# A change to a kernel

A Trainium2 kernel in raw Bass. Each change is traced through the code before it is run; then its result is given, and at the end why.

## The inputs

From the reference program:

~~~python
kernel_name = 'mk_decoder_postln_d2_seqx_r8_daa6f8'
~~~

The reference program's inputs, by name, type and shape:

~~~text
x: float32 [64, 64, 128]
ctx_1024: float32 [64, 64, 128]
mask_BxS2_bk0: bool [64, 64]
L0_attn_Wq: float32 [128, 128]
L0_attn_bq: float32 [128]
L0_attn_Wk: float32 [128, 128]
L0_attn_bk: float32 [128]
L0_attn_Wv: float32 [128, 128]
L0_attn_bv: float32 [128]
L0_attn_Wo: float32 [128, 128]
L0_attn_bo: float32 [128]
L0_attn_rel_bias: float32 [16, 257]
L0_xattn_Wq: float32 [128, 128]
L0_xattn_Wk: float32 [128, 128]
L0_xattn_Wv: float32 [128, 128]
L0_xattn_Wo: float32 [128, 128]
L0_ffn_Ws1: float32 [128, 64]
L0_ffn_Ws2: float32 [64, 128]
L0_ffn_W1: float32 [8, 128, 64]
L0_ffn_W2: float32 [8, 64, 128]
L0_ffn_Wr: float32 [128, 8]
L1_attn_proj_mat: float32 [8, 128]
L1_attn_Wq: float32 [128, 128]
L1_attn_bq: float32 [128]
L1_attn_Wk: float32 [128, 128]
L1_attn_bk: float32 [128]
L1_attn_Wv: float32 [128, 128]
L1_attn_bv: float32 [128]
L1_attn_Wo: float32 [128, 128]
L1_attn_bo: float32 [128]
L1_xattn_g1: float32 [128]
L1_xattn_b1: float32 [128]
L1_xattn_g2: float32 [128]
L1_xattn_b2: float32 [128]
L1_xattn_Wq: float32 [128, 1024]
L1_xattn_Wkv: float32 [128, 2048]
L1_xattn_Wout: float32 [1024, 128]
L1_ffn_norm1_w: float32 [128]
L1_ffn_w1: float32 [512, 128]
L1_ffn_act_scale: float32 [1]
L1_ffn_act_bias: float32 [1]
L1_ffn_norm2_w: float32 [512]
L1_ffn_w2: float32 [128, 512]
~~~

## The kernel

This version passes the check below. Parts that the changes do not touch are left out, as marked.

~~~python
from contextlib import ExitStack
import numpy as np
import concourse.bass as bass
from concourse import mybir
F32 = mybir.dt.float32
BF16 = mybir.dt.bfloat16
I32 = mybir.dt.int32
ALU = mybir.AluOpType
ACT = mybir.ActivationFunctionType
AX = mybir.AxisListType
P = 128
S = 64
B = 64
H = 16
DH = 8
NT = B * S // P
# ... lines 17 to 32 left out
def columns(widths):
    at, where = 0, {}
    for name, width in widths.items():
        where[name] = (at, at + width)
        at += width
    return where, at
# ... lines 39 to 44 left out
class Chain:
    def __init__(self, eng, sem, i, per):
        self.eng, self.sem, self.at, self.n = eng, sem, Count(i, per), 0
    def __call__(self, ins):
        self.n += 1
        ins.then_inc(self.sem, 1)
        self.eng.wait_ge(self.sem, self.at(self.n))
# ... lines 52 to 66 left out
def self_and_cross_attention_phase(nc, ctx, c, name):
    sb = lambda n, shape, dt=F32: ctx.enter_context(nc.sbuf_tensor(n, shape, dt))
    sem = lambda n: c["sem"](n)
    w, k = c["w"], c["const"]
    stream, moments, rstd, ps = c["stream"], c["moments"], c["rstd"], c["psum"]
# ... lines 72 to 78 left out
    EARLY, LATE = slice(0, 24), slice(24, NT)
# ... lines 80 to 93 left out
    a = {n: sem("a_" + n) for n in (shared + "scores softened based").split()}
    s = {n: sem("c_" + n) for n in (shared + "ctx_in0 ctx_in1 ctx_in2 staged ctx_stats ctx_measured cT_sb roped q16 qx rough").split()}
    variances, roots, inverses = sem("ac_variances"), sem("ac_roots"), sem("ac_inverses")
    with nc.Block() as block:
# ... lines 98 to 106 left out
        def _(pe):
# ... lines 108 to 128 left out
            def a_scores(n):
# ... lines 130 to 134 left out
                for b in range(2):
                    for half in range(2):
                        rows = slice(half * S, half * S + S)
# ... lines 138 to 140 left out
            def a_turn_probs(n):
# ... lines 142 to 148 left out
                for h in range(H):
                    j, rows = h // 2, slice(h % 2 * S, h % 2 * S + S)
# ... lines 151 to 184 left out
            def rough(n):
                d, t = divmod(n, 2)
                pe.wait_ge(s["kx"], n + 1)
                pe.wait_ge(s["q16"], d + 1)
                if n >= 1:
                    pe.wait_ge(s["tops"], n)
                else:
                    pe.wait_ge(a["softened"], NT)
                for b in range(2):
                    for half in range(2):
                        rows = slice(half * S, half * S + S)
                        last = nc.tensor.matmul(ps[b * S:(b + 1) * S, half, :], QT16[rows, d % DUOS, t * P + b * S:t * P + (b + 1) * S],
                                                KX[rows, n % 2, b, :, :], start=True, stop=True)
                last.then_inc(s["rough"], 1)
            def scores(n):
# ... lines 200 to 206 left out
                for b in range(2):
                    for e in range(2):
                        for half in range(2):
                            rows = slice(half * S, half * S + S)
# ... lines 211 to 250 left out
            for n in range(NT):
# ... lines 252 to 262 left out
                if n == NT - 2:
                    rough(0)
# ... lines 265 to 277 left out
            rough(1)
            for n in range(NT):
# ... lines 280 to 287 left out
                if n + 2 < NT:
                    rough(n + 2)
# ... lines 290 to 303 left out
        def _(act):
            def a_columns_of(d):
# ... lines 306 to 309 left out
                nc.scalar.copy(A["xT"][:, :], ps[:, IN, 0:W]).then_inc(a["xT_sb"], 1)
# ... lines 311 to 318 left out
            def columns_of(d):
# ... lines 320 to 323 left out
                nc.scalar.copy(C["xT"][:, :], ps[:, IN, 0:W]).then_inc(s["xT_sb"], 1)
                nc.scalar.copy(cT[:, :], ps[:, IN, W:2 * W]).then_inc(s["cT_sb"], 1)
            def queries_cast(d):
                act.wait_ge(s["proj_sb"], 2 * d + 2)
                if d >= DUOS:
                    act.wait_ge(s["rough"], 2 * (d - DUOS) + 2)
                nc.scalar.copy(QT16[:, d % DUOS, :], QT[:, d % DUOS, :]).then_inc(s["q16"], 1)
# ... lines 331 to 345 left out
            def turned_out(n, s, of):
# ... lines 347 to 349 left out
                nc.scalar.copy(of["aoT"][:, n % 2, :], ps[:, PV, 256:256 + P]).then_inc(s["aoT_sb"], 1)
# ... lines 351 to 393 left out
        def _(dve):
            def a_values(d):
# ... lines 396 to 398 left out
                for par in range(2):
                    rows = slice(par * S, par * S + S)
# ... lines 401 to 441 left out
            def values(d):
# ... lines 443 to 445 left out
                for par in range(2):
                    rows = slice(par * S, par * S + S)
# ... lines 448 to 450 left out
            def row_tops(n):
                dve.wait_ge(s["rough"], n + 1)
# ... lines 453 to 580 left out
        def _(pool):
# ... lines 582 to 604 left out
            def keys(n):
                d, t = divmod(n, 2)
                pool.wait_ge(s["proj_sb"], 2 * d + 2)
                if n >= 2:
                    pool.wait_ge(s["rough"], n - 1)
# ... lines 610 to 621 left out
def experts_and_fourier_phase(nc, ctx, c, name):
    sb = lambda n, shape, dt=F32: ctx.enter_context(nc.sbuf_tensor(f"{name}_{n}", shape, dt))
    s = {n: c["sem"](f"{name}_{n}") for n in (
        "consts lifted staged based xT_ps xT_sb k_ps k_sb v_ps v_sb q_ps q_sb z_ps reduced rounded wrapped feats kv_ps kv_sb kvT_ps kvT_sb o_ps o_sb "
        "y_ps kept steps out_read mats_in ab_ps ab_sb mask_in ctx_in var root scales var2 root2 masked latents latent_steps0 latent_steps1").split()}
    e = {n: c["sem"](f"e_{n}") for n in (
        "staged xT_ps xT_sb logits_ps logits_read gap expgap router_steps barred up relued hidden lowered out_read measured "
        "variances roots inverses").split()}
    w, ps = c["w"], c["psum"]
# ... lines 631 to 666 left out
    EARLY, LATE = slice(0, (G - 2) * T), slice((G - 2) * T, NT)
# ... lines 668 to 670 left out
    logits, best, chosen = (room[:, at:at + T * E].rearrange("p (t e) -> p t e", e=E) for at in (3072, 3104, 3136))
# ... lines 672 to 689 left out
    lat, cx, keep, drop = c["l_lat"], c["l_cx"], c["l_keep"], c["l_drop"]
# ... lines 691 to 695 left out
    with nc.Block() as block:
# ... lines 697 to 703 left out
        def _(pe):
# ... lines 705 to 770 left out
            def angles(N):
# ... lines 772 to 783 left out
                for q in range(2):
                    out = ps[:, 2 * (N % 2) + q, :]
                    rows = slice(S * q, S * q + S)
# ... lines 787 to 814 left out
            def latent_products(r):
# ... lines 816 to 821 left out
                for h in range(8 * (r % 2), 8 * (r % 2) + 8):
                    par = h % 2
                    rows = slice(par * S, par * S + S)
                    at = (h % 8 // 2) * P
                    last = nc.tensor.matmul(ps[:, 6 + par, at:at + P], mats[rows, of, h // 2, :], mats[rows, of + 1, h // 2, :],
# ... lines 827 to 841 left out
            def outputs(g, q):
# ... lines 843 to 847 left out
                for pair in range(T // 2):
                    toks = slice(pair * 2 * P, (pair + 1) * 2 * P)
# ... lines 850 to 855 left out
            def combine(g):
# ... lines 857 to 859 left out
                for t in range(T):
                    for q in range(Q4):
                        for half in range(2):
                            at = ((t % 2 * 2 + half) * Q4 + q) * P
                            toks = slice(t * P + half * S, t * P + half * S + S)
                            last = nc.tensor.matmul(ps[half * S:half * S + S, 6, t * P:(t + 1) * P], oT[:, q, toks], w("f_wo")[:, at:at + P],
# ... lines 866 to 918 left out
        def _(act):
# ... lines 920 to 922 left out
            def e_columns_of(g):
# ... lines 924 to 927 left out
                nc.scalar.copy(e_xT[:, g % 2, :], ps[:, XT, :]).then_inc(e["xT_sb"], 1)
# ... lines 929 to 942 left out
            def columns_of(g):
                act.wait_ge(s["xT_ps"], g + 1)
                nc.scalar.copy(xT[:, :], ps[:, x_bank(g), :]).then_inc(s["xT_sb"], 1)
# ... lines 946 to 971 left out
            def keep_kv(g, pair):
# ... lines 973 to 975 left out
                nc.scalar.copy(kvs[:, :, :, :], ps[:, 4:6, :].rearrange("p a (b e m) -> p (a b) e m", b=2, e=2)).then_inc(s["kv_sb"], 1)
            def keep_o(g, q):
# ... lines 978 to 980 left out
                nc.scalar.copy(oT[:, q, :], ps[:, 4 + q % 2, :]).then_inc(s["o_sb"], 1)
            def keep_products(r):
                act.wait_ge(s["ab_ps"], r + 1)
                for par in range(2):
                    heads = slice(8 * (r % 2) + par, 8 * (r % 2) + 8, 2)
                    out = (c["l_A"] if r < 2 else c["l_N"])[:, heads, :]
                    nc.scalar.activation(out, ps[:, 6 + par, :].rearrange("p (h d) -> p h d", d=P), ACT.Copy,
                                         scale=0.125 if r < 2 else 1.0).then_inc(s["ab_sb"], 1)
            def keep_turned(g, pair):
                act.wait_ge(s["kvT_ps"], 2 * g + pair + 1)
                nc.scalar.copy(kvm[:, pair, :, :, :], ps[:, 6:8, :].rearrange("p a (b e m) -> p (a b) e m", b=2, e=2)).then_inc(s["kvT_sb"], 1)
# ... lines 992 to 1044 left out
        def _(dve):
# ... lines 1046 to 1102 left out
            def values(g):
                dve.wait_ge(s["v_ps"], g + 1)
                for n in range(4):
                    odd, b = divmod(n, 2)
                    half = slice(b * S, (b + 1) * S)
# ... lines 1108 to 1134 left out
            def residual(g):
# ... lines 1136 to 1142 left out
                last.then_inc(s["steps"], 1)
                dve.wait_ge(s["steps"], g + 1)
# ... lines 1145 to 1147 left out
            def variances():
                dve.wait_ge(s["mask_in"], 16)
                nc.vector.tensor_scalar(keep[:, :], c["l_mask"][:, 0:NT], 1.0, None, ALU.mult)
# ... lines 1151 to 1230 left out
                            keys(g + 1)
                            values(g + 1)
                        if n == KEYS + 7:
                            queries(g + 1)
                if g >= 1 and n == 4:
                    residual(g - 1)
        @block.gpsimd
        def _(pool):
            nc.gpsimd.tensor_tensor(projX[:, :, :], w("f_proj").unsqueeze(1).to_broadcast([P, H, M]),
                                    c["const"]("headmask").unsqueeze(2).to_broadcast([P, H, M]), ALU.mult).then_inc(s["consts"], 1)
            for g in range(G):
                if g >= 1:
                    pool.wait_ge(s["xT_ps"], g)
                    pool.wait_ge(s["based"], g)
                if (g + 1) * T > LATE.start:
                    pool.wait_ge(e["inverses"], 3)
                if g >= 1:
                    for t in range(T):
                        tile = g * T + t
                        last = nc.gpsimd.tensor_scalar(xs[:, t, :], c["stream"][:, tile, :], c["moments"][:, tile, 0:1],
                                                       c["rstd"][:, tile:tile + 1], ALU.subtract, ALU.mult)
                    last.then_inc(s["staged"], 1)
                pool.wait_ge(s["staged"], g + 1)
                nc.gpsimd.tensor_tensor(c["stream"][:, g * T:(g + 1) * T, :], xs[:, :, :],
                                        w("f_bo").unsqueeze(1).to_broadcast([P, T, P]), ALU.add).then_inc(s["based"], 1)
            pool.wait_ge(s["latents"], 1)
            nc.gpsimd.tensor_tensor(gx[:, 1, :, :], cx[:, :, :], wide(w("l_g1")), ALU.mult).then_inc(s["latent_steps1"], 1)
            pool.wait_ge(s["latent_steps1"], 1)
            nc.gpsimd.tensor_tensor(cx[:, :, :], gx[:, 1, :, :], wide(w("l_b1")), ALU.add).then_inc(s["latent_steps1"], 1)
            pool.wait_ge(s["latent_steps1"], 2)
            pool.wait_ge(s["masked"], 1)
            nc.gpsimd.tensor_tensor(gx[:, 1, :, :], cx[:, :, :], first_two(keep), ALU.mult).then_inc(s["latent_steps1"], 1)
            pool.wait_ge(s["latent_steps1"], 3)
            pool.wait_ge(s["latent_steps0"], 4)
            nc.gpsimd.tensor_tensor(cx[:, :, :], gx[:, 0, :, :], gx[:, 1, :, :], ALU.add)
def latents_bitlinear_phase(nc, ctx, c, name, out):
    sb = lambda n, shape, dt=F32: ctx.enter_context(nc.sbuf_tensor(f"{name}_{n}", shape, dt))
    s = {n: c["sem"](f"{name}_{n}") for n in (
# ... lines 1269 to 1275 stand in the diff
    out = out.rearrange("(n k) s d -> (k s) n d", k=2)
    QB = 4
    Q = B // QB
    TQ = 2
    HID = 512
    HC = HID // P
    MAGIC = 1.5 * 2.0 ** 23
    EPS_NORM, EPS_Q = 1e-8, 1e-5
    rstd2, rstdc, keep, drop, bias = c["l_rstd2"], c["l_rstdc"], c["l_keep"], c["l_drop"], sb("bias", [P, B])
    LATE = slice((G - 1) * T, NT)
    A, N = c["l_A"], c["l_N"]
    mask = c["l_mask"]
    mags, wscale = sb("mags", [P, 2]), sb("wscale", [P, 2])
    ones32 = sb("ones32", [P, P])
    wq, wmean, eps = sb("wq", [P, 2, HID], BF16), sb("wmean", [P, 2]), sb("eps", [P, 1])
    raw = [w("b_w1"), w("b_w2")]
    craw, lat, cx = sb("craw", [P, 2, TQ, P]), c["l_lat"], c["l_cx"]
    gx = sb("gx", [P, 2, TQ, P])
    XT, XT16 = sb("XT", [P, 3, QB, 2, S]), sb("XT16", [P, 3, QB, 2, S], BF16)
    X = sb("X", [P, 2, QB, P])
    th, th16 = sb("th", [P, 2, QB, H, S]), sb("th16", [P, 2, QB, H, S], BF16)
    top = sb("top", [P, 4, PAIRS], BF16)
    prob = sb("prob", [P, 4, 2, 512])
    recip, turned, small = sb("recip", [P, 2, 512]), sb("turned", [P, 512]), sb("small", [P, 16])
    share = sb("share", [P, 2, 2, 2, 512])
    px = sb("px", [P, 2, H, QB, S])
    yT = sb("yT", [P, TQ * P])
    stats, mom1, mom3 = sb("stats", [P, TQ, 6]), sb("mom1", [P, TQ, 2]), sb("mom3", [P, TQ, 2])
    roots = sb("roots", [P, 2, TQ])
    xn, xi, xiT = sb("xn", [P, TQ, P]), sb("xi", [P, TQ, P], BF16), sb("xiT", [P, TQ * P], BF16)
    amax, xscale, deq = sb("amax", [P, TQ]), sb("xscale", [P, TQ]), sb("deq", [P, TQ])
    r, hh, hn = sb("r", [P, TQ, HID]), sb("hh", [P, TQ, HID]), sb("hn", [P, TQ, HID])
    ss2, amax2, hscale, deq2 = sb("ss2", [P, TQ]), sb("amax2", [P, TQ]), sb("hscale", [P, TQ]), sb("deq2", [P, TQ])
    hi, hiT = sb("hi", [P, TQ, HID], BF16), sb("hiT", [P, TQ, HID], BF16)
    z3, std3, normed = sb("z3", [P, TQ, P]), sb("std3", [P, TQ]), sb("normed", [P, 2, TQ, P])
    FIRST, LAST = -9, B + 26
    RO, SC, GA, SU, YB = 0, 2, 4, 6, 7
    def job(step, first):
        n, rest = divmod(step - first, QB)
        return n if rest == 0 and 0 <= n < Q else None
    def chunk(step, first):
# ... lines 1317 to 1323 stand in the diff
            def context_in(q):
                if q >= 3:
                    sp.wait_ge(s["scaled"], q - 1)
                sp.dma_start(craw[:, q % 2, :, :], c["ctx"][:, TQ * q:TQ * q + TQ, :]).then_inc(s[f"ctx_in{q % 2}"], 16)
            def spread(p):
                sp.wait_ge(s["recip"], p + 1)
                if p >= 2:
                    sp.wait_ge(s["px_sb"], 2 * p - 2)
                for n in range(4):
                    for m in range(4):
                        sp.dma_start(share[32 * m:32 * m + 32, p % 2, n // 2, n % 2, :], recip[32 * n:32 * n + 32, p % 2, :]
                                     ).then_inc(s[f"share{n // 2}{p % 2}"], 16)
            def store(q):
                sp.wait_ge(s["normed"], q + 1)
                sp.dma_start(out[:, TQ * q:TQ * q + TQ, :], normed[:, q % 2, :, :]).then_inc(s[f"stored{q % 2}"], 16)
            context_in(1)
            context_in(2)
            for i in range(FIRST, LAST):
                if i % 2 == 0 and 0 <= i - 2 < B:
                    spread((i - 2) // 2)
                if job(i, -16) is not None and job(i, -16) >= 3:
                    context_in(job(i, -16))
                if job(i, 26) is not None:
                    store(job(i, 26))
            for n in range(2):
                sp.wait_ge(s[f"stored{n}"], 16 * Q // 2)
        @block.tensor
        def _(pe):
            def banks_free(i):
                if job(i - 1, -6) is not None:
                    pe.wait_ge(s["XT_sb"], job(i - 1, -6) + 1)
                if job(i - 1, 0) is not None:
                    pe.wait_ge(s["X_sb"], job(i - 1, 0) + 1)
                if job(i - 1, 10) is not None:
                    pe.wait_ge(s["out_read"], job(i - 1, 10) + 1)
                if job(i - 1, 15) is not None:
                    pe.wait_ge(s["r_sb"], TQ * (job(i - 1, 15) + 1))
                if job(i - 1, 21) is not None:
                    pe.wait_ge(s["hiT_sb"], TQ * (job(i - 1, 21) + 1))
            def scores(b):
                q, k = divmod(b, QB)
                if b >= 1:
                    pe.wait_ge(s["exped"], b)
                pe.wait_ge(s["th_sb"], QB * (q + 1))
                for n in range(2):
                    nc.tensor.matmul(ps[:, SC + n, :], XT[:, q % 3, k, :, :], th[:, q % 2, k, 8 * n:8 * n + 8, :], start=True, stop=False)
            def shift(b):
                pe.wait_ge(s["top"], b + 1)
                for j in range(PAIRS):
                    last = nc.tensor.matmul(ps[:, SC + j // 4, (j % 4) * P:(j % 4 + 1) * P],
                                            top[:, b % 4, j:j + 1].to_broadcast([P, P]), ident16[:, :], start=False, stop=(j % 4 == 3))
                last.then_inc(s["scores"], 1)
            def heads(q, k):
                at = heads_at(q, k)
                if q >= 1:
# ... lines 1379 to 1384 stand in the diff
                                            start=True, stop=True)
                last.then_inc(s["th_ps"], 1)
            def gather(b):
                q, k = divmod(b, QB)
                pe.wait_ge(s["X_sb"], q + 1)
# ... lines 1390 to 1400 stand in the diff
                    for n in range(2):
                        at = 32 * (2 * b + n)
                        last = nc.tensor.matmul(ps[at:at + 32, SU, :], ones32[:, 0:32], prob[:, (2 * p + b) % 4, n, :], start=True, stop=True)
                last.then_inc(s["sums"], 1)
            def columns_in(q):
                if q >= 1:
                    pe.wait_ge(s["staged"], q)
                for t in range(TQ):
                    nc.tensor.transpose(ps[:, SC + 1, t * P:(t + 1) * P], lat[:, t, :], ident)
                for t in range(TQ):
                    last = nc.tensor.transpose(ps[:, SC + 1, 256 + t * P:256 + (t + 1) * P], cx[:, t, :], ident)
                last.then_inc(s["latT_ps"], 1)
            def keys_back(q):
                pe.wait_ge(s["XT_sb"], q + 1)
                for b in range(QB):
                    last = nc.tensor.transpose(ps[:, SC, b * P:(b + 1) * P], XT[:, q % 3, b, :, :], ident)
                last.then_inc(s["X_ps"], 1)
            def combine(q, k):
                if q == 0 and k == 0:
                    pe.wait_ge(s["wsteps"], 1)
                if k == 0:
                    pe.wait_ge(s["px_sb"], QB * q + QB)
                    if q >= 1:
                        pe.wait_ge(s["yT_sb"], q)
                for h in range(QB * k, QB * k + QB):
                    last = nc.tensor.matmul(ps[:, YB, 0:256], N[:, h, :], px[:, q % 2, h, :, :], start=(h == 0), stop=(h == H - 1))
                if k == QB - 1:
                    last.then_inc(s["y_ps"], 1)
            def turn_back(q):
                pe.wait_ge(s["yT_sb"], q + 1)
                for t in range(TQ):
                    last = nc.tensor.transpose(ps[:, SC, t * P:(t + 1) * P], yT[:, t * P:(t + 1) * P], ident)
                last.then_inc(s["yt_ps"], 1)
# ... lines 1434 to 1439 stand in the diff
                                            XT16[:, q % 3, k, :, :], start=True, stop=True)
                last.then_inc(s["rough"], 1)
            def tokens_turned(q):
                pe.wait_ge(s["x_ready"], q + 1)
                for t in range(TQ):
                    last = nc.tensor.matmul(ps[:, SU, t * P:(t + 1) * P], xi[:, t, :], ident16[:, :], start=True, stop=True)
                last.then_inc(s["x_ps"], 1)
            def hidden(q):
                pe.wait_ge(s["xiT_sb"], q + 1)
                if q == 0:
                    pe.wait_ge(s["wsteps"], 5)
                for t in range(TQ):
                    nc.tensor.matmul(ps[:, SC + t, :], xiT[:, t * P:(t + 1) * P], wq[:, 0, :], start=True, stop=True).then_inc(s["h_ps"], 1)
            def hidden_turned(q):
                pe.wait_ge(s["q_ready"], q + 1)
                for t in range(TQ):
                    for n in range(HC):
                        last = nc.tensor.matmul(ps[:, SC + t, n * P:(n + 1) * P], hi[:, t, n * P:(n + 1) * P], ident16[:, :],
                                                start=True, stop=True)
                    last.then_inc(s["q_ps"], 1)
            def down(q):
                pe.wait_ge(s["hiT_sb"], TQ * (q + 1))
                for t in range(TQ):
                    for n in range(HC):
                        last = nc.tensor.matmul(ps[:, SU, t * P:(t + 1) * P], hiT[:, t, n * P:(n + 1) * P], wq[:, 1, n * P:(n + 1) * P],
# ... lines 1465 to 1477 stand in the diff
                if job(i, 13) is not None:
                    pairs = min(max(0, (i - 2) // 2 + 1), B // 2)
                    pe.wait_ge(s["sums_read"], pairs)
                    tokens_turned(job(i, 13))
                if 0 <= i - 2 < B:
                    gather(i - 2)
                if i % 2 == 1 and 0 <= i < B:
                    if job(i, 13) is not None:
                        pe.wait_ge(s["xiT_sb"], job(i, 13) + 1)
                    if job(i - 1, 22) is not None:
                        pe.wait_ge(s["d_read"], job(i - 1, 22) + 1)
                    sums((i - 1) // 2)
                if 0 <= i < B:
                    pe.wait_ge(s["exped"], i + 1)
                if job(i, -6) is not None:
                    columns_in(job(i, -6))
                if job(i, 0) is not None:
                    keys_back(job(i, 0))
                if job(i, 10) is not None:
                    turn_back(job(i, 10))
                if job(i, 15) is not None:
                    hidden(job(i, 15))
                if job(i, 21) is not None:
                    hidden_turned(job(i, 21))
                if job(i, 22) is not None:
                    pe.wait_ge(s["sums_read"], min(i // 2, B // 2))
                    if job(i - 1, 13) is not None or job(i - 9, 13) is not None:
                        pe.wait_ge(s["xiT_sb"], min(Q, (i - 13) // QB + 1))
                    down(job(i, 22))
# ... lines 1507 to 1513 stand in the diff
                    rough(i + 1)
        @block.scalar
        def _(act):
            def exponent(b):
                act.wait_ge(s["scores"], b + 1)
                if b == 0:
                    act.wait_ge(s["masked"], 1)
                if b >= 4:
                    act.wait_ge(s["px_ps"], b - 3)
                    act.wait_ge(s["sums"], b // 2 - 1)
                nc.scalar.activation(prob[:, b % 4, :, :], ps[:, SC:SC + 2, :], ACT.Exp, bias=bias[:, b:b + 1]).then_inc(s["exped"], 1)
# ... lines 1525 to 1532 stand in the diff
                               ps[:, at:at + 2, :].rearrange("p a (h b s) -> p (a h) b s", h=2, b=QB)).then_inc(s["th_sb"], 1)
            def keep_columns(q):
                act.wait_ge(s["latT_ps"], q + 1)
                nc.scalar.copy(XT[:, q % 3, :, 1, :], ps[:, SC + 1, 0:256].rearrange("p (b s) -> p b s", s=S))
                nc.scalar.copy(XT[:, q % 3, :, 0, :], ps[:, SC + 1, 256:512].rearrange("p (b s) -> p b s", s=S)).then_inc(s["XT_sb"], 1)
                act.wait_ge(s["XT_sb"], q + 1)
                nc.scalar.copy(XT16[:, q % 3, :, :, :], XT[:, q % 3, :, :, :]).then_inc(s["XT16"], 1)
            def keep_keys(q):
                act.wait_ge(s["X_ps"], q + 1)
                nc.scalar.copy(X[:, q % 2, :, :], ps[:, SC, :].rearrange("p (b d) -> p b d", d=P)).then_inc(s["X_sb"], 1)
            def keep_y(q):
                act.wait_ge(s["y_ps"], q + 1)
                if q >= 1:
                    act.wait_ge(s["yt_ps"], q)
                nc.scalar.copy(yT[:, :], ps[:, YB, 0:256]).then_inc(s["yT_sb"], 1)
            def tokens_turned(q):
                act.wait_ge(s["x_ps"], q + 1)
                nc.scalar.copy(xiT[:, :], ps[:, SU, 0:256]).then_inc(s["xiT_sb"], 1)
            def activate(q):
                act.wait_ge(s["deq1"], q + 1)
                if q == 0:
                    act.wait_ge(s["wsteps"], 5)
                if q >= 1:
                    act.wait_ge(s["ss2"], q)
                for t in range(TQ):
                    act.wait_ge(s["h_ps"], TQ * q + t + 1)
                    nc.scalar.activation(r[:, t, :], ps[:, SC + t, :], ACT.Relu, scale=deq[:, t:t + 1]).then_inc(s["r_sb"], 1)
                act.wait_ge(s["r_sb"], TQ * q + TQ)
                nc.scalar.activation(r[:, :, :], r[:, :, :], ACT.Square).then_inc(s["squared"], 1)
            def measure(q):
                act.wait_ge(s["hh"], q + 1)
                for t in range(TQ):
                    last = nc.scalar.activation(r[:, t, :], hh[:, t, :], ACT.Square, accum_out=ss2[:, t:t + 1])
                last.then_inc(s["ss2"], 1)
            def roots_of(q1, q2, q3):
                if q1 is not None:
                    act.wait_ge(s["var1"], q1 + 1)
                    nc.scalar.activation(roots[:, :, :], roots[:, :, :], ACT.Sqrt).then_inc(s["root1"], 1)
                if q2 is not None:
                    act.wait_ge(s["ss2"], q2 + 1)
                    nc.scalar.activation(ss2[:, :], ss2[:, :], ACT.Sqrt, bias=eps[:, :], scale=1.0 / HID).then_inc(s["root2b"], 1)
                if q3 is not None:
                    act.wait_ge(s["var3"], q3 + 1)
                    nc.scalar.activation(std3[:, :], std3[:, :], ACT.Sqrt).then_inc(s["root3"], 1)
            def hidden_turned(q):
                for t in range(TQ):
                    act.wait_ge(s["q_ps"], TQ * q + t + 1)
                    nc.scalar.copy(hiT[:, t, :], ps[:, SC + t, :]).then_inc(s["hiT_sb"], 1)
# ... lines 1581 to 1584 left out
            for i in range(FIRST, LAST):
                if 0 <= i < B:
                    exponent(i)
                q, k = chunk(i, -5)
                if q is not None:
                    keep_heads(q, k)
                if job(i, 13) is not None:
                    tokens_turned(job(i, 13))
                if i % QB == 3:
                    roots_of(job(i, 11), job(i, 19), job(i, 23))
                if job(i, -6) is not None:
                    keep_columns(job(i, -6))
                if job(i, 0) is not None:
                    keep_keys(job(i, 0))
                if job(i, 15) is not None:
                    activate(job(i, 15))
                if job(i, 21) is not None:
                    hidden_turned(job(i, 21))
                if job(i, 9) is not None:
                    keep_y(job(i, 9))
                if job(i, 18) is not None:
                    measure(job(i, 18))
        @block.vector
        def _(dve):
            count = [0]
            def step(ins):
                count[0] += 1
                ins.then_inc(s["steps"], 1)
                dve.wait_ge(s["steps"], count[0])
            def prepare(q):
                if q >= 1:
                    dve.wait_ge(s[f"ctx_in{q % 2}"], 16 * ((q + 1) // 2))
                    dve.wait_ge(s["latT_ps"], q)
                for t in range(TQ if q >= 1 else 0):
                    tile = TQ * q + t
                    nc.vector.tensor_scalar(lat[:, t, :], stream[:, tile, :], moments[:, tile, 0:1], rstd2[:, tile:tile + 1],
                                            ALU.subtract, ALU.mult)
                    nc.vector.tensor_scalar(cx[:, t, :], craw[:, q % 2, t, :], momc[:, tile, 0:1], rstdc[:, tile:tile + 1],
                                            ALU.subtract, ALU.mult)
                for t in range(TQ):
                    tile = TQ * q + t
# ... lines 1626 to 1631 stand in the diff
                    dve.wait_ge(s["scores"], b - 3)
                nc.vector.tensor_reduce(top[:, b % 4, :], ps[:, RO:RO + 2, :].rearrange("p a (j n) -> p (a j) n", n=P), AX.X, ALU.max,
                                        negate=True).then_inc(s["top"], 1)
            def invert(p):
                dve.wait_ge(s["sums"], p + 1)
                if p >= 2:
                    for n in range(2):
                        dve.wait_ge(s[f"share{n}{p % 2}"], 128 * (p // 2))
                nc.vector.transpose(turned[:, :], ps[:, SU, :]).then_inc(s["sums_read"], 1)
                dve.wait_ge(s["sums_read"], p + 1)
                step(nc.vector.reciprocal(small[:, :], turned[:, :].rearrange("p (j n) -> p j n", n=32)[:, :, 0]))
                nc.vector.transpose(recip[:, p % 2, :], small[:, :].unsqueeze(2).to_broadcast([P, 16, 32])).then_inc(s["recip"], 1)
            def divide(b):
                q, k = divmod(b, QB)
                dve.wait_ge(s["px_ps"], b + 1)
                dve.wait_ge(s[f"share{b % 2}{b // 2 % 2}"], 128 * (b // 4 + 1))
                if k == 0 and q >= 2:
                    dve.wait_ge(s["y_ps"], q - 1)
                nc.vector.tensor_tensor(px[:, q % 2, :, k, :], ps[:, GA:GA + 2, :].rearrange("p a (h s) -> p (a h) s", s=S),
                                        share[:, (b // 2) % 2, b % 2, :, :].rearrange("p a (h s) -> p (a h) s", s=S),
                                        ALU.mult).then_inc(s["px_sb"], 1)
            def residual(q):
                x = stream[:, TQ * q:TQ * q + TQ, :]
                dve.wait_ge(s["yt_ps"], q + 1)
                nc.vector.tensor_tensor(x, ps[:, SC, 0:256].rearrange("p (t d) -> p t d", d=P), x, ALU.add).then_inc(s["out_read"], 1)
            def residual_moments(q):
                dve.wait_ge(s["out_read"], q + 1)
                for t in range(TQ):
                    last = nc.vector.bn_stats(stats[:, t, :], stream[:, TQ * q + t, :])
                step(last)
                for t in range(TQ):
                    last = nc.vector.bn_aggr(mom1[:, t, :], stats[:, t, :])
                step(last)
                step(nc.vector.tensor_scalar(roots[:, 0, :], mom1[:, :, 1], LN_EPS, None, ALU.add))
                step(nc.vector.reciprocal(roots[:, 1, :], roots[:, 0, :]))
                step(nc.vector.tensor_tensor(roots[:, 1, :], roots[:, 1, :], mom1[:, :, 1], ALU.mult))
                nc.vector.tensor_scalar(roots[:, 1, :], roots[:, 1, :], EPS_NORM, None, ALU.add).then_inc(s["var1"], 1)
            def quantise(values, to, scales, biggest, inverse):
# ... lines 1670 to 1712 left out
            def down_read(q):
                dve.wait_ge(s["d_ps"], q + 1)
                if q >= 1:
                    dve.wait_ge(s["normed"], q)
                for t in range(TQ):
                    last = nc.vector.scalar_tensor_tensor(z3[:, t, :], ps[:, SU, t * P:(t + 1) * P], deq2[:, t:t + 1],
                                                          stream[:, TQ * q + t, :], ALU.mult, ALU.add)
                last.then_inc(s["d_read"], 1)
            def down_moments(q):
                dve.wait_ge(s["d_read"], q + 1)
                for t in range(TQ):
                    last = nc.vector.bn_stats(stats[:, t, :], z3[:, t, :])
                step(last)
                for t in range(TQ):
                    last = nc.vector.bn_aggr(mom3[:, t, :], stats[:, t, :])
                step(last)
                nc.vector.tensor_scalar(std3[:, :], mom3[:, :, 1], LN_EPS, None, ALU.add).then_inc(s["var3"], 1)
            def normalise(q):
                dve.wait_ge(s["root3"], q + 1)
                step(nc.vector.reciprocal(std3[:, :], std3[:, :]))
                if q >= 2:
                    dve.wait_ge(s[f"stored{q % 2}"], 16 * (q // 2))
                for t in range(TQ):
                    last = nc.vector.tensor_scalar(normed[:, q % 2, t, :], z3[:, t, :], mom3[:, t, 0:1], std3[:, t:t + 1],
                                                   ALU.subtract, ALU.mult)
                last.then_inc(s["normed"], 1)
            def late_scales():
                nc.vector.tensor_scalar(rstd[:, LATE], moments[:, LATE, 1], LN_EPS, None, ALU.add).then_inc(s["stats2"], 1)
                nc.vector.tensor_scalar(bias[:, :], mask[:, NT:NT + B], 1e30, 1e30, ALU.mult, ALU.subtract).then_inc(s["masked"], 1)
                dve.wait_ge(s["root2"], 1)
                nc.vector.reciprocal(rstd[:, LATE], rstd[:, LATE]).then_inc(s["prep"], 1)
                dve.wait_ge(s["prep"], 1)
                nc.vector.tensor_tensor(rstd2[:, LATE], moments[:, LATE, 1], rstd[:, LATE], ALU.mult).then_inc(s["prep"], 1)
                dve.wait_ge(s["prep"], 2)
                nc.vector.tensor_tensor(rstd2[:, LATE], rstd2[:, LATE], rstd[:, LATE], ALU.mult).then_inc(s["prep"], 1)
                dve.wait_ge(s["prep"], 3)
                nc.vector.tensor_scalar(rstd2[:, LATE], rstd2[:, LATE], LN_EPS, None, ALU.add).then_inc(s["stats2"], 1)
                dve.wait_ge(s["root2"], 2)
                nc.vector.reciprocal(rstd2[:, LATE], rstd2[:, LATE]).then_inc(s["prep"], 1)
                dve.wait_ge(s["prep"], 4)
# ... lines 1753 to 1760 stand in the diff
            def weights_quantised():
                dve.wait_ge(s["mag_ps"], 1)
                nc.vector.tensor_scalar(wmean[:, :], ps[:, YB, 0:2], 1.0 / (P * HID), EPS_Q, ALU.mult, ALU.max).then_inc(s["wsteps"], 1)
                dve.wait_ge(s["wsteps"], 1)
                nc.vector.reciprocal(wscale[:, :], wmean[:, :]).then_inc(s["wsteps"], 1)
                dve.wait_ge(s["wsteps"], 2)
                for n in range(2):
                    last = nc.vector.tensor_scalar(r[:, n, :], raw[n], wscale[:, n:n + 1], None, ALU.mult)
                last.then_inc(s["wsteps"], 1)
                dve.wait_ge(s["wsteps"], 3)
                nc.vector.tensor_scalar(r[:, :, :], r[:, :, :], MAGIC, MAGIC, ALU.add, ALU.subtract).then_inc(s["wsteps"], 1)
                dve.wait_ge(s["wsteps"], 4)
                nc.vector.tensor_scalar(wq[:, :, :], r[:, :, :], -1.0, 1.0, ALU.max, ALU.min).then_inc(s["wsteps"], 1)
# ... lines 1774 to 1781 stand in the diff
                if job(i, 12) is not None:
                    tokens(job(i, 12))
                if job(i, 20) is not None:
                    hidden_biggest(job(i, 20))
                if job(i, 21) is not None:
                    hidden_quantised(job(i, 21))
                if job(i, 26) is not None:
                    normalise(job(i, 26))
                if job(i, 11) is not None:
                    residual_moments(job(i, 11))
                if job(i, 23) is not None:
# ... lines 1793 to 1798 stand in the diff
                    invert((i - 1) // 2)
                if job(i, 12) is not None:
                    tokens_quantised(job(i, 12))
                if job(i, 17) is not None:
                    scaled_hidden(job(i, 17))
                if job(i, 10) is not None:
                    residual(job(i, 10))
                if job(i, 22) is not None:
                    down_read(job(i, 22))
        @block.gpsimd
        def _(pool):
            wide = lambda a: a.unsqueeze(1).to_broadcast([P, TQ, P])
            group = lambda a, q: a[:, TQ * q:TQ * q + TQ].unsqueeze(2).to_broadcast([P, TQ, P])
            def prepare(q):
                pool.wait_ge(s["scaled"], q + 1)
                nc.gpsimd.tensor_tensor(gx[:, 0, :, :], lat[:, :, :], wide(w("l_g2")), ALU.mult)
                nc.gpsimd.tensor_tensor(gx[:, 1, :, :], cx[:, :, :], wide(w("l_g1")), ALU.mult).then_inc(s["prep0"], 1)
                pool.wait_ge(s["prep0"], q)
                nc.gpsimd.tensor_tensor(lat[:, :, :], gx[:, 0, :, :], wide(w("l_b2")), ALU.add)
                nc.gpsimd.tensor_tensor(cx[:, :, :], gx[:, 1, :, :], wide(w("l_b1")), ALU.add).then_inc(s["prep1"], 1)
                pool.wait_ge(s["prep1"], q)
                nc.gpsimd.tensor_tensor(gx[:, 0, :, :], cx[:, :, :], group(keep, q), ALU.mult)
                nc.gpsimd.tensor_tensor(gx[:, 1, :, :], lat[:, :, :], group(drop, q), ALU.mult).then_inc(s["prep2"], 1)
                pool.wait_ge(s["prep2"], q)
                nc.gpsimd.tensor_tensor(cx[:, :, :], gx[:, 0, :, :], gx[:, 1, :, :], ALU.add).then_inc(s["staged"], 1)
            def normed_hidden(q):
                pool.wait_ge(s["hh"], q + 1)
                if q >= 1:
                    pool.wait_ge(s["q_ready"], q)
                nc.gpsimd.tensor_tensor(hn[:, :, :], hh[:, :, :], w("b_n2").unsqueeze(1).to_broadcast([P, TQ, HID]), ALU.mult
                                        ).then_inc(s["hn"], 1)
            for i in range(FIRST, LAST):
                if job(i, -8) is not None and job(i, -8) >= 1:
                    prepare(job(i, -8))
                if job(i, 18) is not None:
                    normed_hidden(job(i, 18))
def build(nc, ins, out):
    where_w, n_w = columns(WEIGHTS)
    n_early = where_w["l_g1"][0]
    n_first = where_w["c_wq"][0]
    where_c, n_c = columns(CONST)
    with ExitStack() as ctx:
        sb = lambda n, shape, dt=F32: ctx.enter_context(nc.sbuf_tensor(n, shape, dt))
# ... lines 1842 to 1853 left out
        c = {
            "sem": semaphore,
            "w": weight, "const": lambda n: const[:, slice(*where_c[n])],
# ... lines 1857 to 1859 left out
            "psum": ctx.enter_context(nc.psum_tensor("psum", [P, 8, 512], F32)),
            "l_lat": sb("l_lat", [P, 2, P]), "l_cx": sb("l_cx", [P, 2, P]), "l_mask": sb("l_mask", [P, NT + B], mybir.dt.uint8),
# ... lines 1862 to 1879 left out
        with nc.Block() as block:
# ... lines 1881 to 1888 left out
            def _(act):
# ... lines 1890 to 1892 left out
                nc.scalar.copy(c["ident16"][:, :], c["const"]("ident"))
# ... lines 1894 to 1908 left out
def laid_out(inp):
# ... lines 1910 to 1943 left out
    mask = np.concatenate([m.reshape(NT, P).T, np.concatenate([m.T, np.ones((S, B), bool)])], 1)
# ... lines 1945 to 1959 left out
def kernel(**inputs):
# ... lines 1961 to 1965 left out
    out = nc.dram_tensor("out", (B, S, P), F32, kind="ExternalOutput").ap()
    build(nc, ins, out)
    return run_bass_kernel_spmd(nc, [{f"in_{n}": a for n, a in arrays.items()}], core_ids=[0]).results[0]["out"]
~~~

## The check

Each version is built for the chip and then run in the instruction-level simulator with its race detector on. The run must end, and the outputs must be finite and agree with the reference within bounds. A version can fail by a data race, a semaphore race, a deadlock, NaN or inf, wrong values, a read of memory that it has not written, or a refusal by the build. The simulator fills memory that was never written with NaN and refuses most reads of bytes that still belong to an earlier tile.

## Change 1, to the kernel above

~~~diff
--- before.py
+++ after.py
@@ -1269,7 +1269,7 @@
         "masked stats2 root2 prep mags mag_ps wsteps quant "
         "ctx_in0 ctx_in1 scaled prep0 prep1 prep2 staged latT_ps XT_sb XT16 X_ps X_sb th_ps th_sb rough top scores exped sums sums_read recip share00 share01 share10 share11 "
         "px_ps px_sb y_ps yT_sb yt_ps out_read var1 root1 x_ready x_ps xiT_sb deq1 h_ps r_sb squared hh ss2 root2b hn q_ready q_ps hiT_sb "
-        "d_ps d_read var3 root3 normed stored0 stored1 steps asteps").split()}
+        "d_ps d_read var3 root3 normed stored0 stored1 steps asteps ones th16").split()}
     w, ps = c["w"], c["psum"]
     stream, moments, rstd, momc = c["stream"], c["moments"], c["rstd"], c["ctx_moments"]
     ident, ident16 = c["const"]("ident"), c["ident16"]
@@ -1317,7 +1317,7 @@
         n, k = divmod(step - first, QB)
         return (n, k) if 0 <= n < Q else (None, None)
     def heads_at(q, k):
-        return GA if q == 0 and k % 2 == 1 else RO
+        return GA if (q, k) in ((0, 1), (0, 3), (1, 0)) else RO
     with nc.Block() as block:
         @block.sync
         def _(sp):
@@ -1379,6 +1379,7 @@
                     pe.wait_ge(s["th_sb"], QB * q + k)
                 elif k >= 2:
                     pe.wait_ge(s["th_sb"], k - 1)
+                    pe.wait_ge(s["th16"], k - 1)
                 pe.wait_ge(s["XT_sb"], q + 1)
                 for j in range(QB):
                     last = nc.tensor.matmul(ps[:, at + j // 2, (j % 2) * 256:(j % 2 + 1) * 256], A[:, QB * k + j, :], XT[:, q % 3, :, 1, :],
@@ -1390,11 +1391,15 @@
                 pe.wait_ge(s["exped"], b + 1)
                 if b >= 1:
                     pe.wait_ge(s["px_sb"], b)
+                else:
+                    pe.wait_ge(s["th_sb"], QB + 1)
                 for n in range(2):
                     last = nc.tensor.matmul(ps[:, GA + n, :], X[:, q % 2, k, :], prob[:, b % 4, n, :], start=True, stop=True)
                 last.then_inc(s["px_ps"], 1)
             def sums(p):
                 pe.wait_ge(s["exped"], 2 * p + 2)
+                if p == 0:
+                    pe.wait_ge(s["ones"], 1)
                 if p >= 1:
                     pe.wait_ge(s["sums_read"], p)
                 for b in range(2):
@@ -1434,6 +1439,8 @@
             def rough(b):
                 q, k = divmod(b, QB)
                 pe.wait_ge(s["th_sb"], QB * (q + 1))
+                if b == 0:
+                    pe.wait_ge(s["th16"], QB)
                 pe.wait_ge(s["XT16"], q + 1)
                 for j in range(PAIRS):
                     last = nc.tensor.matmul(ps[:, RO + j // 4, (j % 4) * P:(j % 4 + 1) * P], th16[:, q % 2, k, 2 * j:2 * j + 2, :],
@@ -1465,13 +1472,15 @@
                                                 start=(n == 0), stop=(n == HC - 1))
                 last.then_inc(s["d_ps"], 1)
             for i in range(FIRST, LAST):
-                if i == -6:
+                if i == 2:
                     pe.wait_ge(s["mags"], 1)
                     nc.tensor.matmul(ps[:, YB, 0:2], ones32[:, :], mags[:, :], start=True, stop=True).then_inc(s["mag_ps"], 1)
                 banks_free(i)
                 if 0 <= i < B:
                     scores(i)
                     shift(i)
+                if i == -1:
+                    rough(0)
                 q, k = chunk(i, -5)
                 if q is not None:
                     heads(q, k)
@@ -1507,7 +1516,7 @@
                 q, k = chunk(i, 6)
                 if q is not None:
                     combine(q, k)
-                if 0 <= i + 1 < B:
+                if 1 <= i + 1 < B:
                     q, k = chunk(i, -5)
                     if q is not None:
                         pe.wait_ge(s["th_sb"], QB * q + k + 1)
@@ -1525,8 +1534,11 @@
             def keep_heads(q, k):
                 act.wait_ge(s["th_ps"], QB * q + k + 1)
                 at = heads_at(q, k)
-                nc.scalar.copy(th[:, q % 2, :, QB * k:QB * k + QB, :].rearrange("p b h s -> p h b s"),
-                               ps[:, at:at + 2, :].rearrange("p a (h b s) -> p (a h) b s", h=2, b=QB))
+                keep = nc.scalar.copy(th[:, q % 2, :, QB * k:QB * k + QB, :].rearrange("p b h s -> p h b s"),
+                                      ps[:, at:at + 2, :].rearrange("p a (h b s) -> p (a h) b s", h=2, b=QB))
+                if q == 0:
+                    keep.then_inc(s["th_sb"], 1)
+                    return
                 if q >= 2:
                     act.wait_ge(s["rough"], QB * (q - 1))
                 nc.scalar.copy(th16[:, q % 2, :, QB * k:QB * k + QB, :].rearrange("p b h s -> p h b s"),
@@ -1626,6 +1638,11 @@
                     last = nc.vector.tensor_scalar(stream[:, tile, :], stream[:, tile, :], moments[:, tile, 0:1], rstd[:, tile:tile + 1],
                                                    ALU.subtract, ALU.mult)
                 last.then_inc(s["scaled"], 1)
+            def first_heads(k):
+                dve.wait_ge(s["th_ps"], k + 1)
+                at = heads_at(0, k)
+                nc.vector.tensor_copy(th16[:, 0, :, QB * k:QB * k + QB, :].rearrange("p b h s -> p h b s"),
+                                      ps[:, at:at + 2, :].rearrange("p a (h b s) -> p (a h) b s", h=2, b=QB)).then_inc(s["th16"], 1)
             def row_tops(b):
                 dve.wait_ge(s["rough"], b + 1)
                 if b >= 4:
@@ -1753,8 +1770,6 @@
                 nc.vector.tensor_tensor(rstd2[:, LATE], rstd2[:, LATE], rstd[:, LATE], ALU.mult).then_inc(s["prep"], 1)
                 dve.wait_ge(s["prep"], 5)
             def weights_measured():
-                nc.vector.memset(ones32[:, :], 1.0)
-                nc.vector.memset(eps[:, :], EPS_NORM)
                 for n in range(2):
                     last = nc.vector.tensor_reduce(mags[:, n:n + 1], raw[n], AX.X, ALU.add, apply_absolute_value=True)
                 last.then_inc(s["mags"], 1)
@@ -1774,8 +1789,11 @@
             late_scales()
             for i in range(FIRST, LAST):
                 if i == -7:
+                    nc.vector.memset(eps[:, :], EPS_NORM)
+                    nc.vector.memset(ones32[:, :], 1.0).then_inc(s["ones"], 1)
+                if i == 1:
                     weights_measured()
-                if i == -3:
+                if i == 3:
                     weights_quantised()
                 if 0 <= i < B:
                     row_tops(i)
@@ -1793,6 +1811,8 @@
                     down_moments(job(i, 23))
                 if job(i, -9) is not None:
                     prepare(job(i, -9))
+                if -5 <= i < -1:
+                    first_heads(i + 5)
                 if 0 <= i - 2 < B:
                     divide(i - 2)
                 if i % 2 == 1 and 0 <= i < B:
~~~

### Trace

1. The diff, hunk by hunk.
- Semaphores `ones` and `th16` are added.
- `heads_at` also returns GA (banks 4, 5) for (1, 0); (0, 0) and (0, 2) stay on RO (banks 0, 1).
- PE `heads`: for q = 0, k >= 2, an added wait `th16 >= k - 1`.
- PE `gather(0)`: waits `th_sb >= 5`.
- PE `sums(0)`: waits `ones >= 1`.
- PE `rough(0)`: waits `th16 >= 4`.
- The `mags` matmul into bank YB (7) moves from i = -6 to i = 2; `rough(0)` moves ahead of `heads` in step i = -1.
- The tail `rough(i + 1)` now starts at b = 1.
- ACT `keep_heads` for q = 0: only the fp32 copy into `th`, which now carries `th_sb`.
- DVE `first_heads(k)`: new copy from `ps[:, at:at + 2, :]` into `th16[:, 0, ...]`, increments `th16`.
- The memsets of `ones32` and `eps` leave `weights_measured`.
- They run at i = -7; `weights_measured` moves to i = 1, `weights_quantised` to i = 3.
- `first_heads(i + 5)` is called for i = -5 to -2.

2. Schedule of `heads`. `chunk(i, -5)` is `divmod(i + 5, 4)`: i = -5 gives (0, 0), -4 gives (0, 1), -3 gives (0, 2), -2 gives (0, 3), -1 gives (1, 0), and i = 58 gives (15, 3). Banks: (0, 0) writes 0 and 1, (0, 1) 4 and 5, (0, 2) 0 and 1, (0, 3) 4 and 5, (1, 0) 4 and 5. Each call writes `ps[:, at + j // 2, (j % 2) * 256:...]` for j = 0..3, which fills both banks on all 128 partitions, then raises `th_ps` by 1.

3. The two readers of those banks for q = 0. ACT: `act.wait_ge(s["th_ps"], QB * q + k + 1)`, for k = 0 the value 1, then `nc.scalar.copy` out of `ps[:, at:at + 2, :]`. DVE: `dve.wait_ge(s["th_ps"], k + 1)`, also 1, then `nc.vector.tensor_copy` out of the same `ps[:, at:at + 2, :]`. Before the change ScalarE made both copies; now two engines read the same bytes of banks 0 and 1. Does anything order the DVE read after the ACT read, or the reverse?
- `first_heads` holds one wait, on `th_ps`; it does not wait on `th_sb`.
- `keep_heads` with q = 0 holds one wait, on `th_ps`, and returns; it does not wait on `th16`.
- DVE neighbours ahead of `first_heads(0)`: `late_scales` (waits `root2`), `prepare(0)` at i = -9, the memsets at i = -7, and `prepare(1)` at i = -5, which waits `ctx_in1 >= 16` and `latT_ps >= 1`. `latT_ps` comes from PE `columns_in(0)` at i = -6, earlier than `heads(0, 0)`. None of these follows ACT's `keep_heads(0, 0)`.
- ACT neighbour ahead: `keep_columns(0)` at i = -6, waiting on `latT_ps` and its own `XT_sb`; no DVE semaphore.
Both reads are released by the same increment, `th_ps = 1`, and neither waits on the other.

4. Is read against read harmful here? The Trainium skill, page "PSUM — Partial Sum Buffer", states that two engines on one bank and quadrant at once raise a collision error, a ScalarE read with a VectorE read included, and that colliding readers mostly get wrong data; its rule is to guard PSUM by bank with semaphores. Both copies span all four quadrants of banks 0 and 1. This is an unordered pair, a PSUM bank conflict, at i = -5.

5. The remaining trips. k = 1: PE `heads(0, 1)` has no `th_sb` wait; ACT waits `th_ps >= 2`, DVE `first_heads(1)` waits `th_ps >= 2`, both on banks 4 and 5, again unordered. k = 2: `heads(0, 2)` waits `th_sb >= 1` and `th16 >= 1`, which orders its writes after both reads of k = 0, but the two reads of k = 2 share `th_ps >= 3` only. k = 3 repeats it with `th_ps >= 4`. The pair occurs four times.

6. Writes over banks that DVE now reads. `heads(0, 3)` waits `th_sb >= 2` and `th16 >= 2`, covering k = 1 on GA. `rough(0)` writes RO after `th_sb >= 4` and `th16 >= 4`, which covers k = 2's reads and gives it all of `th16[:, 0]`. `heads(1, 0)` writes GA with only `th_sb >= 4` and `XT_sb >= 2` of its own; the DVE read `first_heads(3)` is covered because the PE has already passed `th16 >= 4` in `rough(0)` earlier in the same step. That line closes it.

7. `th_sb` counts. For q = 0 one increment per k on the fp32 copy; for q >= 1 one on the bf16 copy. The total after (q, k) stays 4q + k + 1. `gather(0)` at i = 2 writes GA after `th_sb >= 5`, raised by `keep_heads(1, 0)`, the last ACT reader of GA. `rough(0)` also waits `XT16 >= 1`, from `keep_columns(0)` at i = -6.

8. RO after the move. `rough(0)` at i = -1 writes banks 0 and 1, `row_tops(0)` reads them after `rough >= 1`, and `heads(1, 1)` at i = 0 overwrites RO after `shift(0)` has waited `top >= 1`. The tail `rough(1)` at i = 0 waits `th_sb >= 6`, so it follows `keep_heads(1, 1)`. Ordered by those three waits.

9. The `mags` matmul at i = 2. It waits `mags >= 1`, raised by DVE at i = 1. It reads `ones32`, memset at i = -7; the PE passed `ones >= 1` in `sums(0)` at i = 1 (`i % 2 == 1`), before it. Bank 7 is next written by `combine(0, 0)` at i = 6, after `wsteps >= 1`, raised by the DVE read of `ps[:, YB, 0:2]` at i = 3. `r` and `wq` readers keep `wsteps >= 5`. A cycle? DVE at i = 3 needs `mag_ps`; PE reaches i = 2 needing `top >= 2` and `mags`, both raised by DVE at i <= 1. No cycle forms there.

10. `eps`. Memset at i = -7 without its own increment; its first reader, ACT `roots_of` at i = 19, has waited on DVE semaphores raised much later, `wsteps >= 5` in `activate(0)` among them. A DVE deadlock at `first_heads`? `th_ps >= 1` needs `XT_sb >= 1`, which needs `columns_in(0)`, with no wait for q = 0; `th16` values come only from earlier k. The chain resolves.

11. Legality and space. `first_heads` has one PSUM input, fp32, and a bf16 SBUF output with three free dimensions, the views ScalarE used. No tensor is added. Two semaphores are added; the body of `semaphore` is left out, so no total can be formed.

12. Weighing. Writes against reads are closed by `th16`, `th_sb >= 5`, `ones` and `wsteps`. The fault that remains is the missing order between ACT `keep_heads(0, k)` and DVE `first_heads(k)`, two reads of the same PSUM banks released by one `th_ps` value. The lack of ordering holds on every schedule and is met first at i = -5 of the last phase, ahead of any wrong value it could cause. The forecast is a data race in the form of a PSUM bank conflict on banks 0 and 1.

Verdict before the run: it fails with a data race (chance of passing: 14 in 100).

### Result

The version failed with a data race.

~~~text
PsumBankConflict: PSUM bank conflict (core 0): Activation READ(psum) and the earlier DVE READ(psum) both use PSUM bank 0, partitions 0-31, and nothing orders them: the earlier instruction is DVE instruction #1328 and engine Activation is only synchronized with DVE instructions through #1315.
Prior Instruction I-17795 : DVE TensorCopy wait:S[l_th_ps]>=1 out=[dt.bfloat16@l_th16_set:[[8192, 128], [64, 4], [1024, 4], [1, 64]]] in=[dt.float32@psum_set:[[4096, 128], [1, 1024]]]  update:S[l_th16]++1
Current Instruction I-16751 : ACT TensorCopy wait:S[l_th_ps]>=1 out=[dt.float32@l_th_set:[[8192, 128], [64, 4], [1024, 4], [1, 64]]] in=[dt.float32@psum_set:[[4096, 128], [1, 1024]]]  update:S[l_th_sb]++1
~~~

## Trying a fix

Step 3 found it: I-17795 is `first_heads(0)` on DVE, I-16751 `keep_heads(0, 0)` on Activation, both released by `l_th_ps` >= 1 on bank 0. Step 5 extends it to four trips. Each needs one read ordered after the other; `l_th_sb`, raised by the ACT copy, supplies that.

~~~diff
--- before.py
+++ after.py
@@ -1641,4 +1641,5 @@
             def first_heads(k):
                 dve.wait_ge(s["th_ps"], k + 1)
+                dve.wait_ge(s["th_sb"], k + 1)
                 at = heads_at(0, k)
                 nc.vector.tensor_copy(th16[:, 0, :, QB * k:QB * k + QB, :].rearrange("p b h s -> p h b s"),
~~~

For q = 0, `th_sb` reaches k + 1 only after ACT has read the banks, so all four pairs are ordered. The PE's `th16` waits keep later writes and ACT reads behind DVE. No cycle forms: `keep_heads(0, k)` needs only `th_ps`, and `prepare(1)` precedes `first_heads(0)`. Later `th_sb` increments follow the counted ones on ACT. The remaining risk is a second fault in the moved weight steps or in left-out lines. Chance of passing: 88 in 100.

The patched version passed the check.

The run confirms that the added `th_sb` wait removes the reported conflict and brings no deadlock; the patched version was not run on a chip. It cures the fault for all four values of k by ordering each DVE read after ACT's. It gives up the overlap of the two reads; the split of the copies stays. The `th_ps` wait is now implied. In place of the added wait, not beside it, a `th16 >= k + 1` wait before ACT's copy for q = 0 in `keep_heads` would order the pair the other way; with both waits each engine would wait for the other. That form was not run.

## Why change 1 failed

The deciding rule is in the Trainium skill, page "PSUM — Partial Sum Buffer": two engines may not touch one bank and quadrant at once, reads against reads included. By that page a chip is harmed too when the reads overlap: a collision error, and mostly wrong data for the readers (not run on a chip). Before the change ScalarE made both copies, so its own queue kept the two reads apart.

The trace in hindsight. Steps 3, 4 and 5 decided it and hold: neither engine waits for the other, the PSUM rule covers read against read, and the pair recurs for each k.

Step 11 left the semaphore total open because of left-out lines; the run reached the simulator, so the build accepted both new semaphores. The repeats for k = 1 to 3 follow from the code and are not shown by the message.

The trace named no second fault. The patched version keeps the moved weight steps and the new waits of steps 6 to 10, and it passed with them.

To carry over. When a PSUM evacuation is split between ScalarE and VectorE, check that two reads of one bank and quadrant are ordered against each other; a shared wait on the matmul's semaphore orders each after the write only.
